# A change to a kernel

A Trainium2 kernel in raw Bass. Each change is traced through the code before it is run; then its result is given, and at the end why.

## The inputs

From the reference program:

~~~python
kernel_name = 'mk_macaron_d1_jaxref_r2_a18db4'
~~~

The reference program's inputs, by name, type and shape:

~~~text
L0_attn_x: float32 [8, 1024, 512]
L0_attn_Wq: float32 [256, 512]
L0_attn_Wk: float32 [256, 512]
L0_attn_Wv: float32 [512, 512]
L0_attn_Wog: float32 [512, 512]
L0_attn_Wi: float32 [8, 512]
L0_attn_bi: float32 [8]
L0_attn_Wf: float32 [8, 512]
L0_attn_bf: float32 [8]
L0_attn_ln_w: float32 [512]
L0_attn_ln_b: float32 [512]
L0_attn_Wout: float32 [512, 512]
L0_ffn_U1: float32 [512, 128]
L0_ffn_V1: float32 [128, 2048]
L0_ffn_b1: float32 [2048]
L0_ffn_U2: float32 [2048, 128]
L0_ffn_V2: float32 [128, 512]
L0_ffn_b2: float32 [512]
~~~

## The kernel

This version passes the check below. Parts that the changes do not touch are left out, as marked.

~~~python
from contextlib import ExitStack
import concourse.bass as bass
from concourse import mybir
P = 128
F32 = mybir.dt.float32
F32R = mybir.dt.float32r
ALU = mybir.AluOpType
ACT = mybir.ActivationFunctionType
LN_EPS = 1e-5
CELL_EPS = 1e-6
CAP = 15.0
class At:
    def __init__(self, pair, offset):
        self.pair, self.offset = pair, offset
    def __add__(self, k):
        return At(self.pair, self.offset + k)
    @property
    def parity(self):
        return self.offset % 2
    def count(self, per_step, more=0):
        return self.pair * (2 * per_step) + (self.offset * per_step + more)
    def turn(self):
        return self.pair + self.offset // 2
def as_f32(ap):
    return ap.bitcast(F32)
class Handover:
# ... lines 27 to 31 left out
    def load(self, sp, view):
        for i in range(2):
            sp.dma_start(self.x[:, 2 * i:2 * i + 2], view[:, 2 * i:2 * i + 2]).then_inc(self.loaded[i], 16)
# ... lines 35 to 47 left out
class Staging:
# ... lines 49 to 59 left out
    def behind(self, k, column=None):
        column = self.sources[k].shape[1] - 1 if column is None else column
# ... lines 62 to 70 left out
    def high(self, act, i):
        k, cols = self.parts[i]
        act.wait_ge(self.loaded[i % self.SLOTS], 16 * (i // self.SLOTS + 1))
        self.nc.scalar.activation(self.place[k][0][:, cols], self.slot(i), ACT.Copy, scale=0.5 if k in self.halved else 1.0)\
            .then_inc(self.rounded, 1)
        if i + self.AHEAD < len(self.parts):
            self.load(act, i + self.AHEAD)
    def low(self, dve, i):
        k, cols = self.parts[i]
        dve.wait_ge(self.rounded, i + 1)
        self.nc.vector.scalar_tensor_tensor(self.place[k][1][:, cols], self.slot(i), 0.5 if k in self.halved else 1.0,
                                            as_f32(self.place[k][0][:, cols]), ALU.mult, ALU.subtract).then_inc(self.split, 1)
def ffn_phase(nc, name, x_in, x_out, weights, staging, this, following, next_view, beside, stored, stored_before, at_act_end):
    T, D = x_in.shape
    TOK = 512
    TILES = TOK // P
    KD = D // P
    FT = staging.sources[f"{name} V1"].shape[1] // P
    NB = T // TOK
    RING = 4
    LAG = 3
    NORM_AT = 5
    TURN_AT = (10, 12, 13, 15)
# ... lines 94 to 99 stand in the diff
    with ExitStack() as ctx:
        def sb(label, shape, dt=F32):
            return ctx.enter_context(nc.sbuf_tensor(f"{name}_{label}", shape, dt))
        def sem(label):
            return ctx.enter_context(nc.semaphore(f"{name}_{label}"))
        x_slot = (this.x, sb("x_odd", [P, TILES, D]))
        xb = sb("xb", [P, 2, TILES, D])
        xn = sb("xn", [P, TILES, D])
        xt_hi = sb("xt_hi", [P, KD, TOK], F32R)
        xt_lo = sb("xt_lo", [P, KD, TOK], F32R)
        y_out = weights["out_buffer"]
        p_hi, p_lo = sb("p_hi", [P, TOK], F32R), sb("p_lo", [P, TOK], F32R)
        q_hi, q_lo = sb("q_hi", [P, TOK], F32R), sb("q_lo", [P, TOK], F32R)
        h_hi, h_lo = sb("h_hi", [P, RING, TOK], F32R), sb("h_lo", [P, RING, TOK], F32R)
        stats = sb("stats", [P, TILES, 6])
        mv = sb("mv", [P, TILES, 2])
        veps = sb("veps", [P, TILES])
        rstd = sb("rstd", [P, TILES])
        to_bank = [ctx.enter_context(nc.psum_tensor(f"{name}_to{i}", [P, 512], F32)) for i in range(2)]
        p_bank = ctx.enter_context(nc.psum_tensor(f"{name}_pb", [P, TOK], F32))
        q_bank = ctx.enter_context(nc.psum_tensor(f"{name}_qb", [P, TOK], F32))
        h_bank = [ctx.enter_context(nc.psum_tensor(f"{name}_hb{i}", [P, TOK], F32)) for i in range(RING)]
        loaded = [sem("loaded0"), sem("loaded1")]
        stats_raw, stats_done, veps_done, rstd_done = sem("stats_raw"), sem("stats_done"), sem("veps_done"), sem("rstd_done")
        xn_done, xb_done = sem("xn_done"), sem("xb_done")
        turned, xt_hi_done, xt_lo_done = sem("turned"), sem("xt_hi_done"), sem("xt_lo_done")
        p_done, p_hi_done, p_lo_done = sem("p_done"), sem("p_hi_done"), sem("p_lo_done")
        h_done, gelu_done, h_hi_done, h_lo_done = sem("h_done"), sem("gelu_done"), sem("h_hi_done"), sem("h_lo_done")
        h_used, q_hi_done, q_lo_done = sem("h_used"), sem("q_hi_done"), sem("q_lo_done")
        o_done, y_done = sem("o_done"), sem("y_done")
        (u1_hi, u1_lo), (v1_hi, v1_lo), (u2_hi, u2_lo), (v2_hi, v2_lo) = (staging.place[f"{name} {k}"] for k in ("U1", "V1", "U2", "V2"))
        split_here = beside is not None
        FIRST_PARTS = 3
        OWN_AT = [(0, 0), (0, 2), (0, 3), (0, 5), (0, 7), (0, 9), (0, 11)]
        BESIDE_AT = [(1, 0), (1, 3), (1, 12), (NB - 2, 0), (NB - 2, 3), (NB - 2, 9), (NB - 2, 12),
                     (NB - 1, 1), (NB - 1, 3), (NB - 1, 6), (NB - 1, 8), (NB - 1, 10), (NB - 1, 12)]
# ... lines 136 to 138 left out
        def steps(eng, front, step):
            front(At(0, 0))
            step(At(0, 0), 0, True, True, True)
            step(At(0, 1), 1, False, True, True)
            with eng.Fori(0, NB // 2 - 2) as pair:
                for u in (2, 3):
                    step(At(pair, u), None, False, True, True)
            step(At(0, NB - 2), NB - 2, False, True, False)
            step(At(0, NB - 1), NB - 1, False, False, False)
        @block.sync
        def _(sp):
            def part(n, view):
                i = n.pair * 2 + n.offset
                return view[bass.ds(i, 1)].rearrange("a p j d -> (a p) j d")
            def load(n):
                sp.dma_start(x_slot[n.parity][:, :, :], part(n, src)).then_inc(loaded[n.parity], 16)
            def load_behind(n):
                sp.wait_ge(xn_done, n.count(TILES, TILES))
                sp.wait_ge(xb_done, n.count(TILES, TILES))
                load(n + 2)
            def store(n):
                sp.wait_ge(y_done, n.count(TILES, TILES))
                sp.dma_start(part(n, dst), y_out[:, :, :]).then_inc(stored, 16)
            load(At(0, 1))
            if stored_before is not None:
                sp.wait_ge(*stored_before)
            load_behind(At(0, 0))
            if split_here:
                for to, source in weights["late_rows"]:
                    sp.dma_start(to, source).then_inc(weights["late_loaded"], 16)
            load_behind(At(0, 1))
            with sp.Fori(0, NB // 2 - 2) as pair:
                for u in range(2):
                    store(At(pair, u))
                    load_behind(At(pair, u + 2))
            if following is not None:
                sp.wait_ge(xn_done, (NB - 1) * TILES)
# ... lines 176 to 185 stand in the diff
                pool.wait_ge(stats_done, (n + -1).count(TILES, TILES))
                nc.gpsimd.tensor_tensor(veps[:, :], mv[:, :, 1], weights["ln_eps"][:, 0:TILES], ALU.add).then_inc(veps_done, 1)
                pool.wait_ge(veps_done, (n + -1).count(1, 1))
                nc.gpsimd.tensor_tensor(rstd[:, :], veps[:, :], minus_half[:, 0:TILES], ALU.pow).then_inc(rstd_done, 1)
                if not first:
                    pool.wait_ge(y_done, (n + -1).count(TILES))
                with_bias(n)
            def with_bias(n):
# ... lines 194 to 199 stand in the diff
                for u in (2, 3):
                    front(At(pair, u))
            if following is not None:
                following.deviation(nc, pool)
        @block.scalar
        def _(act):
            def turn(n, k):
                act.wait_ge(turned, n.count(KD, k + 1))
                nc.scalar.activation(xt_hi[:, k], to_bank[k % 2][:, :], ACT.Copy).then_inc(xt_hi_done, 1)
            def p_evac(n):
                act.wait_ge(p_done, n.count(1, 1))
                nc.scalar.activation(p_hi[:, :], p_bank[:, :], ACT.Copy).then_inc(p_hi_done, 1)
            def front(n):
                if split_here:
                    staging.high(act, 0)
                for t in range(KD):
                    turn(n, t)
                if split_here:
                    staging.high(act, 1)
                p_evac(n)
                if split_here:
                    staging.high(act, 2)
            def step(n, number, first, ahead, stats_ahead):
                for j in range(FT):
                    bank = h_bank[j % RING]
                    act.wait_ge(h_done, n.count(FT, j + 1))
# ... lines 226 to 229 left out
                    nc.scalar.activation(h_hi[:, j % RING], bank[:, :], ACT.Copy).then_inc(h_hi_done, 1)
                    if ahead and j - 1 in TURN_AT:
                        turn(n + 1, TURN_AT.index(j - 1))
                    if split_here and (number, j) in OWN_AT:
                        staging.high(act, FIRST_PARTS + OWN_AT.index((number, j)))
                    if split_here and (number, j) in BESIDE_AT:
                        staging.high(act, beside_from + BESIDE_AT.index((number, j)))
                if ahead:
# ... lines 238 to 244 stand in the diff
        def _(dve):
            def tile_stats(n, j):
                if j == 0:
                    dve.wait_ge(loaded[n.parity], (n.turn() + n.parity) * 16)
                nc.vector.bn_stats(stats[:, j], x_slot[n.parity][:, j]).then_inc(stats_raw, 1)
            def tile_moments(j):
                nc.vector.bn_aggr(mv[:, j], stats[:, j]).then_inc(stats_done, 1)
            def tile_norm(n, j):
# ... lines 253 to 255 left out
                nc.vector.tensor_scalar(xn[:, j], x_slot[n.parity][:, j], mv[:, j, 0:1], rstd[:, j:j + 1],
                                        ALU.subtract, ALU.mult).then_inc(xn_done, 1)
            def turn(n, k):
                dve.wait_ge(xt_hi_done, n.count(KD, k + 1))
                nc.vector.tensor_tensor(xt_lo[:, k], to_bank[k % 2][:, :], as_f32(xt_hi[:, k]), ALU.subtract)\
                    .then_inc(xt_lo_done, 1)
            def p_evac(n):
                dve.wait_ge(p_hi_done, n.count(1, 1))
                nc.vector.tensor_tensor(p_lo[:, :], p_bank[:, :], as_f32(p_hi[:, :]), ALU.subtract).then_inc(p_lo_done, 1)
            def residual(n, j):
                if j == 0:
                    dve.wait_ge(xb_done, n.count(TILES, TILES))
                    dve.wait_ge(stored, n.count(16))
                dve.wait_ge(o_done, n.count(TILES, j + 1))
                nc.vector.tensor_tensor(y_out[:, j], to_bank[j % 2][:, :], xb[:, n.parity, j], ALU.add)\
                    .then_inc(y_done, 1)
            def front(n):
                for j in range(TILES):
                    nc.vector.tensor_scalar(xn[:, j], this.x[:, j], this.mv[:, j, 0:1], this.rstd[:, j:j + 1],
                                            ALU.subtract, ALU.mult).then_inc(xn_done, 1)
                if split_here:
                    staging.low(dve, 0)
# ... lines 278 to 281 left out
                if split_here:
                    staging.low(dve, 1)
                next_statistics(n, 1)
                p_evac(n)
                if split_here:
                    staging.low(dve, 2)
# ... lines 288 to 293 left out
            def step(n, number, first, ahead, stats_ahead):
                for j in range(FT):
                    moments_of = STATS_AT.index(j - 1) if stats_ahead and j - 1 in STATS_AT else None
                    if moments_of is not None:
                        dve.wait_ge(stats_raw, (n + 1).count(TILES, moments_of + 1))
                    dve.wait_ge(h_hi_done, n.count(FT, j + 1))
                    nc.vector.tensor_tensor(h_lo[:, j % RING], h_bank[j % RING][:, :], as_f32(h_hi[:, j % RING]), ALU.subtract)\
                        .then_inc(h_lo_done, 1)
                    if moments_of is not None:
# ... lines 303 to 305 left out
                    if ahead and 0 <= j - NORM_AT < TILES:
# ... lines 307 to 310 left out
                        residual(n + -1, O_AT.index(j))
                    if split_here and (number, j) in OWN_AT:
                        staging.low(dve, FIRST_PARTS + OWN_AT.index((number, j)))
                    if split_here and (number, j) in BESIDE_AT:
                        staging.low(dve, beside_from + BESIDE_AT.index((number, j)))
                    if not ahead and following is not None and j == 7:
                        following.statistics(nc, dve)
# ... lines 318 to 325 stand in the diff
            steps(dve, front, step)
        @block.tensor
        def _(pe):
            def product(out, w_hi, w_lo, m_hi, m_lo, start, stop):
                nc.tensor.matmul(out, w_hi, m_hi, start=start, stop=False)
                nc.tensor.matmul(out, w_lo, m_hi, start=False, stop=False)
                return nc.tensor.matmul(out, w_hi, m_lo, start=False, stop=stop)
            def turn(n, k, first=False):
                if k == 0:
                    pe.wait_ge(xn_done, n.count(TILES, TILES))
                    if not first:
                        pe.wait_ge(y_done, (n + -1).count(TILES))
                if k >= 2:
                    pe.wait_ge(xt_lo_done, n.count(KD, k - 1))
                for j in range(TILES):
                    last = nc.tensor.transpose(to_bank[k % 2][:, j * P:(j + 1) * P], xn[:, j, k * P:(k + 1) * P], ident[:, :])
                last.then_inc(turned, 1)
            def p_product(n):
                pe.wait_ge(p_lo_done, n.count(1))
                for k in range(KD):
                    pe.wait_ge(xt_lo_done, n.count(KD, k + 1))
                    last = product(p_bank[:, :], u1_hi[:, k * P:(k + 1) * P], u1_lo[:, k * P:(k + 1) * P],
                                   xt_hi[:, k], xt_lo[:, k], k == 0, k == KD - 1)
                last.then_inc(p_done, 1)
            def h_product(n, j):
# ... lines 351 to 354 left out
                f = slice(j * P, (j + 1) * P)
                product(h_bank[j % RING][:, :], v1_hi[:, f], v1_lo[:, f], p_hi[:, :], p_lo[:, :], True, True)\
                    .then_inc(h_done, 1)
            def q_product(n, j):
                if j == 0:
                    pe.wait_ge(q_lo_done, n.count(1))
                pe.wait_ge(h_lo_done, n.count(FT, j + 1))
                r = slice(j * P, (j + 1) * P)
                last = product(q_bank[:, :], u2_hi[:, r], u2_lo[:, r], h_hi[:, j % RING], h_lo[:, j % RING],
                               j == 0, j == FT - 1)
                last.then_inc(h_used, 1)
# ... lines 366 to 371 stand in the diff
                    pe.wait_ge(y_done, n.count(TILES, j - 1))
                t = slice(j * P, (j + 1) * P)
                product(to_bank[j % 2][:, :], q_hi[:, t], q_lo[:, t], v2_hi[:, :], v2_lo[:, :], True, True)\
                    .then_inc(o_done, 1)
            def front(n):
                for k in range(KD):
# ... lines 378 to 381 left out
            def step(n, number, first, ahead, stats_ahead):
# ... lines 383 to 399 left out
                if not ahead:
                    for j in range(TILES):
                        o_product(n, j, False)
            steps(pe, front, step)
def mlstm_phase(nc, x_in, x_out, seq, weights, staging, this, following, next_view, stored, stored_before, at_act_end):
    T, D = x_in.shape
    H = 8
    DK, DV = 32, D // H
    DV1 = DV + 1
    C = P
    TOK = 2 * C
    KD = D // P
    G = 2
    HG = H // G
    NS = T // TOK
    GATES = 40
    ROWS = 72
# ... lines 417 to 420 left out
    dst = x_out.rearrange("(n c p) d -> n p c d", p=P, c=2)
    with ExitStack() as ctx:
        def sb(label, shape, dt=F32):
            return ctx.enter_context(nc.sbuf_tensor(f"cell_{label}", shape, dt))
        def sem(label):
            return ctx.enter_context(nc.semaphore(f"cell_{label}"))
        def psum(label, shape):
            return ctx.enter_context(nc.psum_tensor(f"cell_{label}", shape, F32))
# ... lines 429 to 436 left out
        x_res, y_out = weights["out_buffer"][:, 0:2], weights["out_buffer"][:, 2:4]
# ... lines 438 to 443 left out
        q_d = sb("q_d", [P, 2, G, TOK])
        k_t = sb("k_t", [P, G, TOK])
        k_w = sb("k_w", [P, 2, 2, H * DK])
        v1 = sb("v1", [P, 2, 2, H, DV1])
# ... lines 448 to 458 left out
        state_bd = sb("state_bd", [P, G, HG, DV1])
# ... lines 460 to 468 left out
        n_b = psum("n_b", [P, G, 512])
# ... lines 470 to 478 left out
        S = {k: sem(k) for k in names.split()}
# ... lines 480 to 484 left out
        NEXT_PARTS = range(staging.first_of("ffn2 U1"), staging.behind("ffn2 V2"))
# ... lines 486 to 498 left out
        def _(sp):
            def part(n, view):
                return view[bass.ds(n.pair * 2 + n.offset, 1)].rearrange("a p c d -> (a p) c d")
            def load_ln(n):
                sp.dma_start(x_ln[:, n.parity], part(n, src)).then_inc(ln_loaded[n.parity], 16)
            def load_res(n):
                sp.dma_start(x_res[:, :, :], part(n, src)).then_inc(S["res_loaded"], 16)
            def write_parts(n, split, parts, scratch, written):
                sp.wait_ge(S[split], n.count(1, 1))
                sp.dma_start(scratch.rearrange("i p t -> p i t"), as_f32(parts[:, :, :, :]).rearrange("p i g t -> p i (g t)"))\
                    .then_inc(S[written], 16)
            def read_stack(n, order, stack, scratch, written, stacked):
                sp.wait_ge(S[written], n.count(16, 16))
                for i, part in enumerate(order):
                    sp.dma_start(as_f32(stack[i * DK:(i + 1) * DK]).rearrange("p j g t -> p j (g t)"),
                                 scratch[part].rearrange("(j p) t -> p j t", p=DK)).then_inc(S[stacked], 16)
# ... lines 515 to 520 left out
            def spread_d(n):
                sp.wait_ge(S["chain"], n.count(CHAIN, D_SUMMED))
                sp.dma_start(d_scratch, d_sum[:, :]).then_inc(S["d_written"], 16)
                sp.wait_ge(S["d_written"], n.count(16, 16))
                for j in range(HG):
                    sp.dma_start(e_d[j * DK:(j + 1) * DK, n.parity],
                                 d_scratch.rearrange("(g j) t -> j g t", j=HG)[j].partition_broadcast(DK)).then_inc(S["e_d_loaded"], 16)
                sp.dma_start(d_wide[:, :, :].rearrange("p h t -> p (h t)"), d_scratch.rearrange("h t -> (h t)").partition_broadcast(P))\
                    .then_inc(S["d_wide_loaded"], 16)
            def step(n, res, ln):
                if res:
                    write_both(n + 1)
                    spread_d(n + 1)
                    sp.wait_ge(S["s_done"], n.count(4, 4))
                    read_both(n + 1)
                if ln:
                    sp.wait_ge(S["turned"], (n + 1).count(2, 2))
                    load_ln(n + 3)
                sp.wait_ge(S["y_done"], n.count(2, 2))
                sp.dma_start(part(n, dst), y_out[:, :, :]).then_inc(stored, 16)
                if res:
                    load_res(n + 1)
            sp.wait_ge(*stored_before)
            load_res(At(0, 0))
            sp.wait_ge(S["turned"], 2)
            load_ln(At(0, 2))
            spread_d(At(0, 0))
            write_both(At(0, 0))
            read_both(At(0, 0))
            with sp.Fori(0, NS // 2 - 2) as pair:
                for u in range(2):
                    step(At(pair, u), True, True)
            for n in range(NS - 4, NS):
                if n == NS - 2:
                    sp.wait_ge(S["turned"], 2 * NS)
                    sp.wait_ge(stored, 16 * (NS - 2))
                    following.load(sp, next_view)
# ... lines 558 to 563 stand in the diff
            nc.gpsimd.memset(rows[:, :], 0.0).then_inc(S["made"], 1)
            nc.gpsimd.memset(zeros[:, :], 0.0).then_inc(S["made"], 1)
            nc.gpsimd.memset(m_run[:, :], 0.0).then_inc(S["made"], 1)
            nc.gpsimd.memset(keep_m[:, :], 0.0).then_inc(S["made"], 1)
            nc.gpsimd.memset(keep_c[:, :], 0.0).then_inc(S["made"], 1)
            def x_rstd(n):
                pool.wait_ge(S["stats_done"], (n + -2).count(2, 2))
# ... lines 571 to 579 left out
            def spread(n, c):
                if c == 0:
                    pool.wait_ge(S["n_done"], n.count(2, c + 1))
                else:
                    pool.wait_ge(S["ho_done"], n.count(2, 2))
                if c == 1 and n.parity == 1:
                    pool.wait_ge(S["keep_c_done"], n.turn() + 1)
                for g in range(G):
                    pool.wait_ge(S["c_done"], n.count(4, 2 * c + g + 1))
                    nc.gpsimd.tensor_tensor(state_bd[:, g], state[:, g].unsqueeze(1).broadcast_to([P, HG, DV1]),
                                            head_mask[:, :].unsqueeze(2).broadcast_to([P, HG, DV1]), ALU.mult)\
                        .then_inc(S["bd_done"], 1)
# ... lines 592 to 614 left out
        def _(act):
            def turn(n, first=False):
                if not first:
                    act.wait_ge(S["og_mm"], n.count(2))
                for b in range(2):
                    act.wait_ge(S["turned"], n.count(2, b + 1))
                    nc.scalar.activation(xt_hi[:, 2 * b:2 * b + 2], xt_bank[b][:, :], ACT.Copy).then_inc(S["xt_hi_done"], 1)
# ... lines 622 to 627 left out
            def q_evac(n):
                act.wait_ge(S["q_mm"], n.count(1, 1))
                nc.scalar.activation(q_s[:, :], wb[0][:, :], ACT.Copy, scale=QK_SCALE).then_inc(S["q_done"], 1)
            def q_round(n):
                act.wait_ge(S["q_done"], n.count(1, 1))
                act.wait_ge(S["q_written"], n.count(16))
                nc.scalar.activation(q_parts[:, 0], q_s[:, :, :], ACT.Copy).then_inc(S["q_hi_done"], 1)
            def k_evac(n):
                act.wait_ge(S["k_mm"], n.count(1, 1))
                act.wait_ge(S["k_written"], n.count(16))
                nc.scalar.activation(k_parts[:, 0], wb[1][:, :], ACT.Copy).then_inc(S["k_hi_done"], 1)
                nc.scalar.activation(k_t[:, :, :], wb[1][:, :], ACT.Copy).then_inc(S["k_done"], 1)
# ... lines 640 to 647 left out
            def og_finish(n, c):
                act.wait_ge(S["og_tanh_done"], n.count(2, c + 1))
                nc.scalar.activation(og[:, :], og[:, :], ACT.Copy, scale=0.5, bias=0.5).then_inc(S["og_done"], 1)
            def e_cols(n):
                act.wait_ge(S["cols_done"], n.count(1, 1))
                nc.scalar.activation(e_last[:, :, :], cols[:, n.parity, :, 64:72], ACT.Exp).then_inc(S["e_cols_done"], 1)
                nc.scalar.activation(e_m[:, n.parity], cols[:, n.parity, :, 32:40], ACT.Exp, scale=-1.0).then_inc(S["e_cols_done"], 1)
            def e_d_evac(n):
                act.wait_ge(S["e_d_loaded"], n.count(16 * HG, 16 * HG))
                nc.scalar.activation(e_d[:, n.parity], e_d[:, n.parity], ACT.Exp).then_inc(S["e_d_done"], 1)
            def decay_weights(n, c, g):
                act.wait_ge(S["e_done"], n.count(2, g + 1))
                act.wait_ge(S["cols_done"], n.count(1, 1))
                for j in range(HG):
                    r = g * HG + j
                    last = nc.scalar.activation(wt[:, g, j, c], wt[:, g, j, c], ACT.Exp, bias=cols[:, n.parity, c, r:r + 1])
                last.then_inc(S["wt_done"], 1)
            def new_evac(n):
                act.wait_ge(S["new_done"], n.count(1, 1))
                act.wait_ge(S["c_done"], n.count(4))
                nc.scalar.activation(new_part[:, :, :, :], new_bank, ACT.Copy).then_inc(S["new_copied"], 1)
            def hot_evac(n, c):
                act.wait_ge(S["hot_mm"], n.count(2, c + 1))
                nc.scalar.activation(hot_hi[:, :, :], wb[c][:, :], ACT.Copy).then_inc(S["hot_hi_done"], 1)
            def front(n):
# ... lines 673 to 683 left out
                v_evac(n, 1)
                turn(n + 1)
                og_evac(n, 1)
                og_finish(n, 1)
                e_d_evac(n)
                new_evac(n)
                gate_tanh(n + 1)
# ... lines 691 to 712 stand in the diff
                if ahead:
                    v_evac(n + 1, 0)
                    og_evac(n + 1, 0)
                    e_cols(n + 1)
                    og_finish(n + 1, 0)
                    v_evac(n + 1, 1)
                    e_d_evac(n + 1)
                hot_evac(n, 0)
# ... lines 721 to 727 stand in the diff
                if ahead:
                    og_evac(n + 1, 1)
                    og_finish(n + 1, 1)
                hot_evac(n, 1)
                if ln_ahead:
                    gate_tanh(n + 2)
            steps(act, front, step)
            at_act_end()
        @block.vector
        def _(dve):
            def x_stats(n):
                dve.wait_ge(ln_loaded[n.parity], n.turn() * 16)
                for j in range(2):
                    nc.vector.bn_stats(stats[:, j], x_ln[:, n.parity, j]).then_inc(S["stats_raw"], 1)
# ... lines 742 to 745 left out
            def x_norm(n):
                dve.wait_ge(S["rstd_done"], (n + -2).count(1, 1))
                for j in range(2):
                    nc.vector.tensor_scalar(x_ln[:, n.parity, j], x_ln[:, n.parity, j], mv[:, j, 0:1], rstd[:, j:j + 1],
                                            ALU.subtract, ALU.mult).then_inc(S["xn_done"], 1)
            def turn(n):
                for b in range(2):
                    dve.wait_ge(S["xt_hi_done"], n.count(2, b + 1))
                    ks = slice(2 * b, 2 * b + 2)
                    nc.vector.tensor_tensor(xt_lo[:, ks], xt_bank[b][:, :], as_f32(xt_hi[:, ks]), ALU.subtract)\
                        .then_inc(S["xt_lo_done"], 1)
            def gate_chain(n):
# ... lines 758 to 762 left out
                f, i, m, m_prev = gate[:, 0], gate[:, 1], m_run[:, 1:TOK + 1], m_run[:, 0:TOK]
# ... lines 764 to 781 left out
                for c in range(2):
                    t = slice(c * C, (c + 1) * C)
                    last = (c + 1) * C - 1
# ... lines 785 to 791 left out
            def q_low(n):
                dve.wait_ge(S["q_hi_done"], n.count(1, 1))
                nc.vector.tensor_tensor(q_parts[:, 1], q_s[:, :, :], as_f32(q_parts[:, 0]), ALU.subtract).then_inc(S["q_lo_done"], 1)
# ... lines 795 to 806 left out
            def q_decayed(n):
                dve.wait_ge(S["e_d_done"], n.count(1, 1))
                dve.wait_ge(S["q_done"], n.count(1, 1))
                nc.vector.tensor_tensor(q_d[:, n.parity], q_s[:, :], e_d[:, n.parity], ALU.mult).then_inc(S["q_d_done"], 1)
            def exponents(n, g):
                dve.wait_ge(S["d_wide_loaded"], n.count(16, 16))
                nc.vector.tensor_tensor(wt[:, g].rearrange("p j c t -> p (j c) t"),
                                        d_wide[:, g * HG:(g + 1) * HG].rearrange("p j (c t) -> p (j c) t", c=2),
                                        mask[:, :].unsqueeze(1).broadcast_to([P, 2 * HG, C]), ALU.add).then_inc(S["e_done"], 1)
            def attend(n, c, g):
                dve.wait_ge(S["wt_done"], n.count(4, 2 * c + g + 1))
                dve.wait_ge(S["s_done"], n.count(4, 2 * c + g + 1))
                nc.vector.tensor_tensor(a[:, g].rearrange("p (j t) -> p j t", j=HG), s_b[:, :].rearrange("p (j t) -> p j t", j=HG),
                                        wt[:, g, :, c], ALU.mult).then_inc(S["a_done"], 1)
            def normalise(n, c):
                dve.wait_ge(S["n_done"], n.count(2, c + 1))
                dve.wait_ge(S["e_cols_done"], n.count(2, 2))
                num = n_b[:, :, 0:HG * DV1].rearrange("p g (h e) -> p g h e", e=DV1)
                qn = num[:, :, :, DV]
                nc.vector.scalar_tensor_tensor(den[:, :, :], qn, -1.0, e_m[:, n.parity, c].rearrange("p (g h) -> p g h", g=G),
                                               ALU.mult, ALU.max).then_inc(S["den_step"], 1)
                dve.wait_ge(S["den_step"], n.count(8, 4 * c + 1))
                nc.vector.tensor_tensor(den[:, :, :], qn, den[:, :, :], ALU.max).then_inc(S["den_step"], 1)
                dve.wait_ge(S["den_step"], n.count(8, 4 * c + 2))
                nc.vector.tensor_scalar(den[:, :, :], den[:, :, :], CELL_EPS, None, ALU.add).then_inc(S["den_step"], 1)
                dve.wait_ge(S["den_step"], n.count(8, 4 * c + 3))
                nc.vector.reciprocal(rden[:, :, :], den[:, :, :]).then_inc(S["den_step"], 1)
                dve.wait_ge(S["den_step"], n.count(8, 4 * c + 4))
                nc.vector.tensor_tensor(h[:, :].rearrange("p (g h e) -> p g h e", g=G, e=DV), num[:, :, :, 0:DV],
                                        rden[:, :, :].unsqueeze(3).broadcast_to([P, G, HG, DV]), ALU.mult)\
                    .then_inc(S["h_done"], 1)
            def update_state(n, c):
                if c == 0:
                    dve.wait_ge(S["new_copied"], n.count(1, 1))
                    dve.wait_ge(S["bd_done"], n.count(4))
                else:
                    dve.wait_ge(S["bd_done"], n.count(4, 2))
                for g in range(G):
                    last = (c + 1) * C - 1
# ... lines 846 to 853 left out
            def h_statistics(n, c):
                dve.wait_ge(S["h_done"], n.count(2, c + 1))
# ... lines 856 to 859 left out
            def gated(n, c):
                dve.wait_ge(S["h_stats_done"], n.count(2, c + 1))
                dve.wait_ge(S["ogw_done"], n.count(4, 2 * c + 2))
                nc.vector.scalar_tensor_tensor(h[:, :], h[:, :], h_mv[:, 0:1], ogw[:, c], ALU.subtract, ALU.mult)\
# ... lines 864 to 868 left out
            def hot_evac(n, c):
                dve.wait_ge(S["hot_hi_done"], n.count(2, c + 1))
                nc.vector.tensor_tensor(hot_lo[:, :, :], wb[c][:, :], as_f32(hot_hi[:, :, :]), ALU.subtract)\
                    .then_inc(S["hot_lo_done"], 1)
            def residual(n, c):
                if c == 0:
                    dve.wait_ge(S["res_loaded"], n.count(16, 16))
                    dve.wait_ge(stored, n.count(16))
                dve.wait_ge(S["y_mm"], n.count(2, c + 1))
                nc.vector.tensor_tensor(y_out[:, c], wb[c][:, :], x_res[:, c], ALU.add).then_inc(S["y_done"], 1)
            def first_norm(n):
                for j in range(2):
                    r = 2 * n.offset + j
                    nc.vector.tensor_scalar(x_ln[:, n.parity, j], x_ln[:, n.parity, j], this.mv[:, r, 0:1], this.rstd[:, r:r + 1],
                                            ALU.subtract, ALU.mult).then_inc(S["xn_done"], 1)
            def front(n):
# ... lines 885 to 887 left out
                dve.wait_ge(S["made"], MADE)
                gate_chain(n)
                q_low(n)
                k_low(n)
                cols_evac(n)
                k_weighted(n)
# ... lines 894 to 911 stand in the diff
                    following.statistics(nc, dve)
                if ahead:
                    q_low(n + 1)
                attend(n, 0, 1)
                if ln_ahead:
                    x_moments(n + 2)
# ... lines 918 to 930 stand in the diff
                if ahead:
                    k_weighted(n + 1)
# ... lines 933 to 938 stand in the diff
                if not n.offset:
# ... lines 940 to 946 stand in the diff
                h_statistics(n, 1)
# ... lines 948 to 956 stand in the diff
                hot_evac(n, 1)
                if ahead:
                    q_decayed(n + 1)
# ... lines 960 to 965 stand in the diff
        def _(pe):
            def product(out, pairs):
                for i, (w_hi, w_lo, m_hi, m_lo) in enumerate(pairs):
                    nc.tensor.matmul(out, w_hi, m_hi, start=(i == 0), stop=False)
                    nc.tensor.matmul(out, w_lo, m_hi, start=False, stop=False)
                    last = nc.tensor.matmul(out, w_hi, m_lo, start=False, stop=(i == len(pairs) - 1))
                return last
            def turn(n):
                pe.wait_ge(S["xn_done"], n.count(2, 2))
                for b in range(2):
                    for k in (2 * b, 2 * b + 1):
                        for j in range(2):
                            last = nc.tensor.transpose(xt_bank[b][:, (k % 2) * TOK + j * P:(k % 2) * TOK + (j + 1) * P],
                                                       x_ln[:, n.parity, j, k * P:(k + 1) * P], ident[:, :])
                    last.then_inc(S["turned"], 1)
# ... lines 981 to 985 left out
            def gate_pass(n, i):
                k, part = i // 3, i % 3
                s = slice(k * GATES, (k + 1) * GATES)
                last = nc.tensor.matmul(gb[0:GATES, 0:TOK], w["gate"][1 if part == 1 else 0][:, s],
                                        xt_lo[:, k] if part == 2 else xt_hi[:, k], start=(i == 0), stop=(i == GATE_PASSES - 1))
                if i == GATE_PASSES - 1:
                    last.then_inc(S["gates_done"], 1)
# ... lines 993 to 996 left out
            def qk_part(bank, n, base):
                for g in range(G):
                    at = [slice(k * 2 * G * P + base + g * P, k * 2 * G * P + base + (g + 1) * P) for k in range(KD)]
                    last = product(bank[:, g * TOK:(g + 1) * TOK],
                                   [(w["qk"][0][:, s], w["qk"][1][:, s], xt_hi[:, k], xt_lo[:, k]) for k, s in enumerate(at)])
# ... lines 1002 to 1004 left out
            def k_proj(n):
                qk_part(wb[1], n, G * P).then_inc(S["k_mm"], 1)
# ... lines 1007 to 1015 left out
            def turn_rows(n):
                pe.wait_ge(S["chain"], n.count(CHAIN, CHAIN))
                for c in range(2):
                    last = nc.tensor.transpose(gb[:, 256 + c * ROWS:256 + (c + 1) * ROWS], rows[0:ROWS, c * C:(c + 1) * C],
                                               ident[0:ROWS, 0:ROWS])
                last.then_inc(S["rows_turned"], 1)
            def turn_k(n):
                pe.wait_ge(S["k_done"], n.count(1, 1))
                pe.wait_ge(S["v_done"], n.count(2, 1))
                for c in range(2):
                    for g in range(G):
                        last = nc.tensor.transpose(wb[0][:, c * 256 + g * P:c * 256 + (g + 1) * P],
                                                   k_t[:, g, c * C:(c + 1) * C], ident[:, :])
                last.then_inc(S["kt_mm"], 1)
            def scores_ready(n, c, g):
                pe.wait_ge(S["a_done"], n.count(4, 2 * c + g))
                pe.wait_ge(S["k_stacked"], n.count(48, 48))
                pe.wait_ge(S["q_stacked"], n.count(48, 48))
            def score(n, c, g, j):
                s = slice(c * C, (c + 1) * C)
                last = nc.tensor.matmul(s_b[:, j * C:(j + 1) * C], k_stack[:, j, g, s], q_stack[:, j, g, s], start=True, stop=True)
                if j == HG - 1:
                    last.then_inc(S["s_done"], 1)
            def scores(n, c, g):
                scores_ready(n, c, g)
                for j in range(HG):
                    score(n, c, g, j)
            def first_scores(n):
                pe.wait_ge(S["og_tanh_done"], n.count(2, 2))
                scores(n, 0, 0)
            def gates_and_first_scores(after, n):
                gates_ready(after)
                for i in range(GATE_PASSES):
                    gate_pass(after, i)
                    if i == GATE_PASSES - HG - 1:
                        pe.wait_ge(S["og_tanh_done"], n.count(2, 2))
# ... lines 1052 to 1069 stand in the diff
                for c in range(2):
                    for g in range(G):
                        for j in range(HG):
                            r = g * HG + j
                            last = nc.tensor.matmul(new_bank[j * DK:(j + 1) * DK, c, g],
                                                    k_w[:, n.parity, c, r * DK:(r + 1) * DK], v1[:, n.parity, c, r],
                                                    start=True, stop=True)
                last.then_inc(S["new_done"], 1)
            def turn_h(n, c):
                pe.wait_ge(S["ho_done"], n.count(2, c + 1))
                for k in range(KD):
                    last = nc.tensor.transpose(wb[c][:, k * P:(k + 1) * P], ho[:, k * P:(k + 1) * P], ident[:, :])
                last.then_inc(S["hot_mm"], 1)
# ... lines 1083 to 1104 left out
            def step(n, ahead, ln_ahead):
                f = n + 1
                if ahead:
                    pe.wait_ge(S["xt_lo_done"], f.count(2, 2))
                    if n.offset:
                        pe.wait_ge(S["y_done"], n.count(2, -1))
                    q_proj(f)
                if ahead:
                    pe.wait_ge(S["y_done"], n.count(2))
                    k_proj(f)
                scores(n, 0, 1)
# ... lines 1116 to 1123 stand in the diff
                    og_proj(f, 0)
                    turn_rows(f)
                scores(n, 1, 1)
                if ln_ahead:
                    turn(n + 2)
                if ahead:
                    pe.wait_ge(S["og_tanh_done"], f.count(2, 1))
                    v_proj(f, 1)
                numerator(n, 1)
                if ahead:
                    state_products(f)
                else:
                    pe.wait_ge(S["y_done"], n.count(2, -1))
# ... lines 1137 to 1142 left out
                if not ahead:
                    pe.wait_ge(S["y_done"], n.count(2))
                turn_h(n, 1)
                if ln_ahead:
# ... lines 1147 to 1151 left out
def macaron_kernel(nc, x, wqk, wvo, wgate, wout, gate_bias, ln_w, ln_b, u1, v1, b1, u2, v2, b2,
# ... lines 1153 to 1158 left out
    with ExitStack() as ctx:
        def sb(label, shape, dt=F32):
            return ctx.enter_context(nc.sbuf_tensor(label, shape, dt))
        def sem(label):
            return ctx.enter_context(nc.semaphore(label))
# ... lines 1164 to 1171 left out
        staging = Staging(nc, sb("staging", [P, Staging.SLOTS, WIDTH]), sources, order, ("ffn1 V2", "ffn2 V2"), sem)
# ... lines 1173 to 1227 left out
        stored = [sem(f"stored{i}") for i in range(3)]
        NB, NS = Bs * seq // 512, Bs * seq // 256
        cell_view = x1[0:4 * P].rearrange("(n p) d -> p n d", p=P)
        with ExitStack() as first:
            for k, d in ffn_parts.items():
                staging.place[f"ffn1 {k}"] = tuple(first.enter_context(nc.sbuf_tensor(f"{k}_{part}", [P, d.shape[1]], F32R))
# ... lines 1234 to 1239 left out
def kernel(**inputs):
# ... lines 1241 to 1246 left out
    NH, PARTS, F_ROW, I_ROW, GATES = 8, 128, 0, 32, 40
# ... lines 1248 to 1287 left out
~~~

## The check

Each version is built for the chip and then run in the instruction-level simulator with its race detector on. The run must end, and the outputs must be finite and agree with the reference within bounds. A version can fail by a data race, a semaphore race, a deadlock, NaN or inf, wrong values, a read of memory that it has not written, or a refusal by the build. The simulator fills memory that was never written with NaN and refuses most reads of bytes that still belong to an earlier tile.

## Change 1, to the kernel above

~~~diff
--- before.py
+++ after.py
@@ -94,6 +94,7 @@
     STATS_AT = (9, 10, 11, 13)
     P_BEFORE = 13
     O_AT = (2, 3, 5, 6)
+    ALL, HALVES = slice(0, TOK), (slice(0, TOK // 2), slice(TOK // 2, TOK))
     assert NB % 2 == 0 and NB >= 6 and FT == 16 and KD == 4 and TURN_AT[-1] == FT - 1
     src = x_in.rearrange("(n p j) d -> n p j d", p=P, j=TILES)
     dst = x_out.rearrange("(n p j) d -> n p j d", p=P, j=TILES)
@@ -176,10 +177,15 @@
                 sp.wait_ge(xb_done, (NB - 1) * TILES)
                 sp.wait_ge(stored, 16 * (NB - 4))
                 following.load(sp, next_view)
-            for n in range(NB - 4, NB):
+            for n in range(NB - 4, NB - 1):
                 store(At(0, n))
-            if following is None:
-                sp.wait_ge(stored, 16 * NB)
+            if following is not None:
+                store(At(0, NB - 1))
+            else:
+                for j in range(TILES):
+                    sp.wait_ge(y_done, (NB - 1) * TILES + j + 1)
+                    sp.dma_start(part(At(0, NB - 1), dst)[:, j:j + 1], y_out[:, j:j + 1]).then_inc(stored, 16)
+                sp.wait_ge(stored, 16 * (NB - 1 + TILES))
         @block.gpsimd
         def _(pool):
             def front(n, first=False):
@@ -194,6 +200,7 @@
                 for j in range(TILES):
                     nc.gpsimd.tensor_tensor(xb[:, n.parity, j], x_slot[n.parity][:, j], b2_half[:, :], ALU.add)\
                         .then_inc(xb_done, 1)
+            pool.wait_ge(xn_done, TILES)
             with_bias(At(0, 0))
             front(At(0, 1), first=True)
             with pool.Fori(0, NB // 2 - 1) as pair:
@@ -238,7 +245,8 @@
                     turn(n + 1, KD - 1)
                     p_evac(n + 1)
                 act.wait_ge(h_used, n.count(FT, FT))
-                nc.scalar.activation(q_hi[:, :], q_bank[:, :], ACT.Copy).then_inc(q_hi_done, 1)
+                for t in (ALL,) if ahead else HALVES:
+                    nc.scalar.activation(q_hi[:, t], q_bank[:, t], ACT.Copy).then_inc(q_hi_done, 1)
             steps(act, front, step)
             at_act_end()
         @block.vector
@@ -318,8 +326,9 @@
                 if ahead:
                     turn(n + 1, KD - 1)
                     p_evac(n + 1)
-                dve.wait_ge(q_hi_done, n.count(1, 1))
-                nc.vector.tensor_tensor(q_lo[:, :], q_bank[:, :], as_f32(q_hi[:, :]), ALU.subtract).then_inc(q_lo_done, 1)
+                for i, t in enumerate((ALL,) if ahead else HALVES):
+                    dve.wait_ge(q_hi_done, n.count(1, 1 + i))
+                    nc.vector.tensor_tensor(q_lo[:, t], q_bank[:, t], as_f32(q_hi[:, t]), ALU.subtract).then_inc(q_lo_done, 1)
                 if not ahead:
                     for j in range(TILES):
                         residual(n, j)
@@ -366,6 +375,8 @@
             def o_product(n, j, behind_turn):
                 if j == 0:
                     pe.wait_ge(q_lo_done, n.count(1, 1))
+                if j == 2 and not behind_turn:
+                    pe.wait_ge(q_lo_done, n.count(1, 2))
                 if j < 2 and behind_turn:
                     pe.wait_ge(xt_lo_done, (n + 1).count(KD, KD - 1 + j))
                 else:
@@ -558,6 +569,7 @@
                 step(At(0, n), n + 1 < NS, n + 3 < NS)
         @block.gpsimd
         def _(pool):
+            pool.wait_ge(S["xn_done"], 2)
             nc.gpsimd.memset(state[:, :, :], 0.0).then_inc(S["made"], 1)
             nc.gpsimd.memset(state_bd[:, :, :, :], 0.0).then_inc(S["made"], 1)
             nc.gpsimd.memset(v1[:, :, :, :, :], 1.0).then_inc(S["made"], 1)
@@ -691,22 +703,18 @@
                 for i in OUT_PARTS[0:2]:
                     staging.high(act, i)
             def step(n, ahead, ln_ahead):
-                if not ahead:
-                    staging.high(act, NEXT_PARTS[0])
                 decay_weights(n, 0, 0)
                 if ahead:
                     q_evac(n + 1)
                     q_round(n + 1)
-                if not ahead:
-                    staging.high(act, NEXT_PARTS[1])
                 decay_weights(n, 0, 1)
-                if not ahead:
-                    for i in NEXT_PARTS[2:8]:
-                        staging.high(act, i)
                 if ahead:
                     k_evac(n + 1)
                 for g in range(G):
                     decay_weights(n, 1, g)
+                if not ahead:
+                    for i in NEXT_PARTS[0:6]:
+                        staging.high(act, i)
                 if not n.offset:
                     for i in OUT_PARTS[2:]:
                         staging.high(act, i)
@@ -721,7 +729,7 @@
                 if ahead:
                     new_evac(n + 1)
                 else:
-                    for i in NEXT_PARTS[8:]:
+                    for i in NEXT_PARTS[6:]:
                         staging.high(act, i)
                 if ln_ahead:
                     turn(n + 2)
@@ -894,18 +902,14 @@
                 turn(n + 1)
                 q_decayed(n)
             def step(n, ahead, ln_ahead):
-                exponents(n, 0)
+                if ahead:
+                    exponents(n, 0)
                 if not n.offset:
                     for i in OUT_PARTS[0:2]:
                         staging.low(dve, i)
-                if not ahead:
-                    staging.low(dve, NEXT_PARTS[0])
-                    attend(n, 0, 0)
-                exponents(n, 1)
-                if ahead:
-                    attend(n, 0, 0)
-                else:
-                    staging.low(dve, NEXT_PARTS[1])
+                if ahead:
+                    exponents(n, 1)
+                attend(n, 0, 0)
                 if ln_ahead:
                     x_stats(n + 2)
                 elif ahead:
@@ -918,13 +922,13 @@
                 if ahead:
                     k_low(n + 1)
                     gate_chain(n + 1)
-                else:
-                    for i in NEXT_PARTS[2:5]:
+                attend(n, 1, 0)
+                if not ahead:
+                    for i in NEXT_PARTS[0:2]:
                         staging.low(dve, i)
-                attend(n, 1, 0)
-                normalise(n, 0)
                 if ln_ahead:
                     x_norm(n + 2)
+                normalise(n, 0)
                 if ahead:
                     cols_evac(n + 1)
                 update_state(n, 0)
@@ -933,6 +937,8 @@
                 h_statistics(n, 0)
                 attend(n, 1, 1)
                 h_moments()
+                if not ahead:
+                    staging.low(dve, NEXT_PARTS[2])
                 gated(n, 0)
                 update_state(n, 1)
                 keep_state(n)
@@ -940,7 +946,7 @@
                     for i in OUT_PARTS[2:]:
                         staging.low(dve, i)
                 if not ahead:
-                    for i in NEXT_PARTS[5:8]:
+                    for i in NEXT_PARTS[3:6]:
                         staging.low(dve, i)
                     hot_evac(n, 0)
                 normalise(n, 1)
@@ -948,9 +954,12 @@
                 if ahead:
                     hot_evac(n, 0)
                 else:
-                    staging.low(dve, NEXT_PARTS[8])
+                    staging.low(dve, NEXT_PARTS[6])
                 h_moments()
                 gated(n, 1)
+                if not ahead:
+                    for i in NEXT_PARTS[7:9]:
+                        staging.low(dve, i)
                 if ln_ahead:
                     turn(n + 2)
                 residual(n, 0)
@@ -960,6 +969,9 @@
                 else:
                     for i in NEXT_PARTS[9:]:
                         staging.low(dve, i)
+                if ahead and not ln_ahead:
+                    for g in range(G):
+                        exponents(n + 1, g)
                 residual(n, 1)
             steps(dve, front, step)
         @block.tensor
@@ -1052,18 +1064,22 @@
                         scores_ready(n, 0, 0)
                     if GATE_PASSES - HG <= i + 1 < GATE_PASSES:
                         score(n, 0, 0, i + 1 - (GATE_PASSES - HG))
+            def numerator_part(n, c, g):
+                if g == 0:
+                    pe.wait_ge(S["h_done"], n.count(2, c))
+                    pe.wait_ge(S["q_d_done"], n.count(1, 1))
+                pe.wait_ge(S["bd_done"], n.count(4, 2 * c))
+                nc.tensor.matmul(n_b[:, g, 0:HG * DV1], q_d[:, n.parity, g, c * C:(c + 1) * C],
+                                 state_bd[:, g].rearrange("p h e -> p (h e)"), start=True, stop=False)
+                pe.wait_ge(S["a_done"], n.count(4, 2 * c + g + 1))
+                for j in range(HG):
+                    last = nc.tensor.matmul(n_b[:, g, j * DV1:(j + 1) * DV1], a[:, g, j * C:(j + 1) * C],
+                                            v1[:, n.parity, c, g * HG + j], start=False, stop=(j == HG - 1))
+                if g == G - 1:
+                    last.then_inc(S["n_done"], 1)
             def numerator(n, c):
-                pe.wait_ge(S["h_done"], n.count(2, c))
-                pe.wait_ge(S["q_d_done"], n.count(1, 1))
                 for g in range(G):
-                    pe.wait_ge(S["bd_done"], n.count(4, 2 * c))
-                    nc.tensor.matmul(n_b[:, g, 0:HG * DV1], q_d[:, n.parity, g, c * C:(c + 1) * C],
-                                     state_bd[:, g].rearrange("p h e -> p (h e)"), start=True, stop=False)
-                    pe.wait_ge(S["a_done"], n.count(4, 2 * c + g + 1))
-                    for j in range(HG):
-                        last = nc.tensor.matmul(n_b[:, g, j * DV1:(j + 1) * DV1], a[:, g, j * C:(j + 1) * C],
-                                                v1[:, n.parity, c, g * HG + j], start=False, stop=(j == HG - 1))
-                last.then_inc(S["n_done"], 1)
+                    numerator_part(n, c, g)
             def state_products(n):
                 pe.wait_ge(S["k_w_done"], n.count(2, 2))
                 pe.wait_ge(S["v_done"], n.count(2, 2))
@@ -1116,8 +1132,13 @@
                 if ahead:
                     pe.wait_ge(S["q_done"], f.count(1, 1))
                     v_proj(f, 0)
-                numerator(n, 0)
-                scores(n, 1, 0)
+                if ahead:
+                    numerator(n, 0)
+                    scores(n, 1, 0)
+                else:
+                    numerator_part(n, 0, 0)
+                    scores(n, 1, 0)
+                    numerator_part(n, 0, 1)
                 if ahead:
                     turn_k(f)
                     pe.wait_ge(S["k_lo_done"], f.count(1, 1))
~~~

### Trace

1. The hunks in order.
 - FFN constants: adds `ALL` and `HALVES`, the column slices 0:512, 0:256 and 256:512.
 - FFN SP tail: with no `following`, the last store becomes four per-tile DMAs on `stored`, and the final wait becomes 16*(NB-1+TILES).
 - FFN pool: `xn_done` wait before the first `with_bias`.
 - FFN ACT and DVE: in the last step q_hi and q_lo are made by halves from `q_bank`, with two increments each of `q_hi_done` and `q_lo_done`.
 - FFN PE: an extra `q_lo_done` wait at j == 2.
 - Cell pool: `xn_done` wait before the memsets.
 - Cell ACT: `NEXT_PARTS` highs move behind the decay weights (0:6 there, 6: later).
 - Cell DVE: the last step's `exponents` move to the end of the step before; the lows are re-spaced; `x_norm` goes ahead of `normalise(n, 0)`.
 - Cell PE: `numerator` is split per g; in the last step `scores(n, 1, 0)` sits between the parts.

2. SP tail. `store` runs for NB-4..NB-2, so NB-1 full stores precede the tile DMAs. Tile j waits `y_done` at (NB-1)*4 + j + 1, which is that tile's residual. The total is 16*(NB-1) + 4*16, equal to the final wait. Could a tile DMA's partial increments satisfy the DVE wait `dve.wait_ge(stored, n.count(16))` for n = NB-1, that is 16*(NB-1)? That wait stands before residual j = 0, and the first tile DMA needs that residual's `y_done`, so only whole earlier stores can meet it. Tile j is read while DVE writes j+1: disjoint bytes of `y_out`. With `following` set, four ordinary stores remain.

3. Pool waits. FFN: DVE `front` opens with four `tensor_scalar` writes to `xn`, each incrementing `xn_done`, and the printed code puts no wait on this phase's pool ahead of them; the value 4 arrives. Cell: `xn_done` reaches 2 from `first_norm(At(0,0))`, whose operand `this.rstd` comes from the previous phase's `following.deviation`. Its call is evidently in the omitted lines before `dve.wait_ge(S["made"], MADE)`; if so there is no cycle. The number of memsets incrementing `made` is unchanged.

4. q halves, counts. Only step NB-1 has `ahead` False. ACT raises `q_hi_done` to NB, then NB+1; DVE waits n.count(1,1) = NB, then NB+1. `q_lo_done` climbs the same way. `o_product` j = 0, 1 reads q columns 0:256 after NB; j = 2, 3 reads 256:512 after NB+1. The j == 2 wait requires `not behind_turn`; the visible call with False is under `if not ahead`. The calls for n-1 are in omitted lines, but their shared bank with the turn calls for behind_turn. The next `q_product` does not exist, so the extra counts mislead nobody.

5. q halves, bank. `q_bank` is one 2 KiB bank. After `q_hi_done` = NB, DVE reads columns 0:256 while ACT may still read 256:512. No bytes are written by either, and q_hi halves are disjoint, so there is no byte race. The Trainium skill on PSUM, however, says that two engines on the same bank and quadrant collide, read against read included, and readers can get wrong data. On silicon this is a real hazard. Whether the check's detector covers two reads is not shown; a detector of memory races needs a write. This remains the open risk.

6. `exponents(n + 1, g)` at the end of step NS-2. It needs `d_wide_loaded` at 16*NS. SP step NS-2 runs `write_both(n + 1)` and `spread_d(n + 1)` before it waits for that step's `y_done`, and both depend on q_low, k_low and `gate_chain(n + 1)`, earlier on DVE. The preceding `following.load` waits `turned` 2*NS, produced in step NS-3, and stores through NS-3. So `residual(n, 1)` is not needed and no cycle forms. Overwriting `wt`: the last reader, `attend(n, 1, 1)`, is earlier on DVE and covered by DVE's own later `den_step` waits in `normalise(n, 1)`, and attend waited for all ACT writes through `wt_done`. The `elif ahead` branch confirms a single step with `ahead and not ln_ahead`, so exponents run once per n and `e_done` ends at the same value.

7. Split numerator in step NS-1. PE order: scores(0,1), part(0,0), scores(1,0), part(0,1), scores(1,1). Part(0,0) needs a_done 1; scores(1,0) needs 2, from attend(0,1), whose s_done 2 came before. DVE attend(1,0) overwrites `a[:, 0]` after s_done 3, which is raised after part(0,0); the tensor engine page has matmuls complete in program order. attend(1,1) overwrites `a[:, 1]` after s_done 4, behind part(0,1). scores(1,1) waits a_done 3, and attend(1,0) precedes `normalise(n, 0)`. n_done rises only in part g = 1. Each g has its own 2 KiB bank of `n_b`, so its start=True clears nothing of the other's. scores(1,0) writes `s_b`, another bank. The h_done wait at g == 0 covers both banks.

8. `x_norm(n + 2)` before `normalise(n, 0)`. It waits `rstd_done`, raised by pool after `x_moments(n + 2)`, earlier on DVE. Could pool sit in `spread(n, 0)` first? That waits `c_done` from `update_state(n, 0)`, which already followed `x_norm` in the passing order, so pool must do x_rstd first. The remaining pool lines are omitted.

9. Staging order. ACT: four decay groups, highs 0..5, `hot_evac(n, 0)`, highs 6.., `hot_evac(n, 1)`. DVE: lows 0,1 after attend(1,0), 2 before gated(0), 3..5 before its hot_evac 0, 6, then 7,8 after gated(1), then 9.. after hot_evac 1. Both go in index order. All wt_done counts now precede every high, so no attend waits on a staging slot. A high's `load` ahead may wait for an earlier low (the lines are omitted). Lows 0..5 depend on normalise, gated(0) and update_state, none needing ACT beyond the decay weights. Lows 7,8 need gated(1), which needs PE and pool, not ACT's hot_evac 1. Lows from 9 keep their place behind hot_evac 1. No cycle appears in what is printed.

10. Weighing. Counts, overwrites and ordering close. The riskiest new access is DVE's read of `q_bank[:, 0:256]` beside ACT's read of the other half: its bytes are ordered by `dve.wait_ge(q_hi_done, n.count(1, 1 + i))`, but the bank sharing is not. If the detector counts simultaneous reads of one bank, B would come first; a pass is somewhat more likely.

Verdict before the run: it passes the check (chance of passing: 64 in 100).

### Result

The version failed with a data race.

~~~text
PsumBankConflict: PSUM bank conflict (core 0): DVE READ(ffn1_qb) and the earlier Activation READ(ffn1_qb) both use PSUM bank 3, partitions 0-31, and nothing orders them: the earlier instruction is Activation instruction #659 and engine DVE is only synchronized with Activation instructions through #658.
Prior Instruction I-963 : ACT Activation out=[dt.float32r@ffn1_q_hi_set+256:[[512, 128], [1, 256]]] in=[dt.float32@ffn1_qb_set+256:[[512, 128], [1, 256]], 0, 1, 0] func=ActivationFunctionType.Copy  update:S[ffn1_q_hi_done]++1
Current Instruction I-1566 : DVE TensorTensor wait:S[ffn1_q_hi_done]>=16 out=[dt.float32r@ffn1_q_lo_set:[[512, 128], [1, 256]]] in=[dt.float32@ffn1_qb_set:[[512, 128], [1, 256]], dt.float32@ffn1_q_hi_set:[[512, 128], [1, 256]]] op=AluOpType.subtract  update:S[ffn1_q_lo_done]++1
~~~

## Trying a fix

Step 5 left this risk open: DVE I-1566 reads `ffn1_qb` after `q_hi_done` >= 16 (#658), while Activation #659 (I-963) reads columns 256:512 of bank 3. DVE must wait for both ACT halves; waiting there keeps `q_lo` and `o_product` by halves, in both FFN phases.

~~~diff
--- before.py
+++ after.py
@@ -327,6 +327,6 @@
                     turn(n + 1, KD - 1)
                     p_evac(n + 1)
-                for i, t in enumerate((ALL,) if ahead else HALVES):
-                    dve.wait_ge(q_hi_done, n.count(1, 1 + i))
+                dve.wait_ge(q_hi_done, n.count(1, 1 if ahead else 2))
+                for t in (ALL,) if ahead else HALVES:
                     nc.vector.tensor_tensor(q_lo[:, t], q_bank[:, t], as_f32(q_hi[:, t]), ALU.subtract).then_inc(q_lo_done, 1)
                 if not ahead:
~~~

In the last step DVE now waits for `q_hi_done` at NB+1, so both ACT reads of `q_bank` precede either DVE read. ACT raises both counts without waiting on `q_lo`, so no cycle forms, and both `q_lo_done` increments remain for PE. Other steps still wait for one count. The main risk is a second fault in the cell phase or the tiled last stores, which the early stop hid; their printed counts close. Chance of passing: 80 in 100.

The patched version passed the check.

The run confirms that waiting for both ACT copies closes the conflict and that no further fault stops the check; the patched version was not run on a chip. The patch cures the fault. It gives up the overlap of DVE's first half with ACT's second copy, so ACT's split no longer hands anything over early. Merging the two ACT copies would also do if DVE's wait went back to `n.count(1, 1)`, since one copy raises `q_hi_done` only to NB. The change's other hunks passed together, and none was tested alone.

## Why change 1 failed

The rule that decides is on the Trainium skill's PSUM page: ScalarE and VectorE must not be in one bank and quadrant at once, two reads included. On a chip an overlap raises `PSUM_COLLISION` (status 1004), and colliding readers mostly get wrong data. Before the change one ACT copy read all of `q_bank`, and DVE's single `dve.wait_ge(q_hi_done, n.count(1, 1))` stood behind it, so no ACT read was left.

The trace in hindsight. Step 5 found the exact pair and cited the read-against-read rule, then left it open. Its sentence "a detector of memory races needs a write" was an assumption: the check as printed lists data races without saying that one side must write, and the skill page counts two reads as a collision. The step should have closed as a failure. Step 10 then said that the bytes are ordered "but the bank sharing is not", and still forecast a pass, ranking an unordered conflict below an assumption about the detector.

Step 4's counts hold, and the patched version relies on them: its DVE wait in the last step is for NB+1.

To carry over. When a PSUM evacuation shared by ACT and DVE is split into column pieces with a handover per piece, check that no engine starts on the bank while the other still has a piece to read and nothing orders the two reads: in one bank and quadrant, two unordered reads already conflict.
